# A change to a kernel

A Trainium2 kernel in raw Bass. Each change is traced through the code before it is run; then its result is given, and at the end why.

## The inputs

From the reference program:

~~~python
kernel_name = 'mk_seq_postln_d1_jaxref_r4_8a79c0'
~~~

The reference program's inputs, by name, type and shape:

~~~text
L0_attn_hidden_states: float32 [8, 1024, 256]
L0_attn_w_in: float32 [1024, 256]
L0_attn_w_conv: float32 [512, 1, 4]
L0_attn_w_xproj: float32 [96, 512]
L0_attn_w_dt: float32 [512, 64]
L0_attn_b_dt: float32 [512]
L0_attn_A_log: float32 [512, 16]
L0_attn_D: float32 [512]
L0_attn_w_out: float32 [256, 512]
L0_ffn_W_qkv: float32 [256, 768]
L0_ffn_b_qkv: float32 [768]
L0_ffn_W_gate: float32 [256, 8]
L0_ffn_b_gate: float32 [8]
L0_ffn_W_experts: float32 [8, 256, 256]
L0_ffn_b_experts: float32 [8, 256]
~~~

## The kernel

This version passes the check below. Parts that the changes do not touch are left out, as marked.

~~~python
from contextlib import ExitStack
import concourse.bass as bass
from concourse import mybir
F32 = mybir.dt.float32
BF16 = mybir.dt.bfloat16
F32R = mybir.dt.float32r
ALU = mybir.AluOpType
ACT = mybir.ActivationFunctionType
AX = mybir.AxisListType
P = 128
NB = 8
T = 1024
TT = T // P
H = 256
KH = H // P
DIN = 512
M = DIN // P
NS = 16
R = 64
KC = 4
PAD = KC - 1
HALF = 512
HEADS = 16
HD = H // HEADS
E = 8
QR = 6 * HD
# ... lines 27 to 32 stand in the diff
    return bass.ds(start, n)
def layer_norm_stats(dve, stats, ln, chain, value):
    mean_e, mean_o, dev_e, dev_o = (stats[:, :, i] for i in (1, 4, 2, 5))
    dve.tensor_tensor(ln[:, 0, :], mean_e, mean_o, ALU.add).then_inc(chain, 1)
    dve.tensor_tensor(ln[:, 2, :], mean_e, mean_o, ALU.subtract).then_inc(chain, 1)
    dve.tensor_tensor(ln[:, 1, :], dev_e, dev_o, ALU.add).then_inc(chain, 1)
    dve.wait_ge(chain, value(3))
    dve.scalar_tensor_tensor(out=ln[:, 2, :], in0=ln[:, 2, :], scalar=0.25, in1=ln[:, 2, :],
                             op0=ALU.mult, op1=ALU.mult).then_inc(chain, 1)
    dve.tensor_scalar(ln[:, 0, :], ln[:, 0, :], -0.5, None, ALU.mult).then_inc(chain, 1)
    dve.wait_ge(chain, value(4))
    return dve.scalar_tensor_tensor(out=ln[:, 1, :], in0=ln[:, 1, :], scalar=1.0 / H, in1=ln[:, 2, :],
                                    op0=ALU.mult, op1=ALU.add)
def mamba_phase(nc, d):
    with ExitStack() as ctx:
        def sb(name, shape, dt=F32):
            return ctx.enter_context(nc.sbuf_tensor(name, shape, dt))
        def sem(name):
            return ctx.enter_context(nc.semaphore(name))
        ps = ctx.enter_context(nc.psum_tensor("ps1", [P, 8, HALF], F32))
        def pair(i):
            return ps[:, 2 * i:2 * i + 2, :].rearrange("p a b -> p (a b)")
        w_in = sb("w_in", [P, 2, KH, 2 * DIN], F32R)
        w_xp = sb("w_xp", [P, M, R + 2 * NS])
        w_dt = sb("w_dt", [R, DIN])
        w_out = sb("w_out", [P, M, H])
        w_conv = sb("w_conv", [P, M, KC])
        b_dt = sb("b_dt", [P, M])
        d_col = sb("d_col", [P, M])
# ... lines 62 to 68 stand in the diff
        h_raw = sb("h_raw", [P, M, PAD + T])
        hs = sb("hs", [P, M, T])
# ... lines 71 to 91 stand in the diff
        eps_col = sb("eps_col1", [P, 1])
        rstd = sb("rstd1", [P, TT])
        s_wi = sem("w_in_loaded")
        s_w = sem("weights_loaded1")
        s_const = sem("constants_ready1")
        s_a = sem("a_exp_done")
        s_wh = sem("w_in_high_part")
# ... lines 99 to 112 left out
        s_bcs = sem("bc_split_step")
# ... lines 114 to 116 left out
        s_relu = sem("relu_done")
        s_exp = sem("exp_done")
        s_ln = sem("log_done")
        s_spc = sem("softplus_step")
        s_dl = sem("delta_done")
        s_spp = sem("softplus_step_pool")
# ... lines 123 to 130 stand in the diff
        s_zc = sem("zC_ready")
        s_y = sem("zC_added")
        s_yg = sem("y_gated")
        s_o = sem("out_proj_done")
        s_r = sem("residual_added")
        s_lns = sem("ln1_step")
# ... lines 137 to 142 left out
        TERMS = tuple((k, w, x) for k in range(KH) for w, x in ((0, 0), (0, 1), (1, 0)))
        block = ctx.enter_context(nc.Block())
        UNITS = M // 2 * NS
# ... lines 146 to 150 left out
        def _(sp):
            def load_xT(b):
                for k in range(KH):
                    sp.dma_start(raw_x[k], d["xT"][ds(b, 1), k * P:(k + 1) * P, :].rearrange("o p t -> p (o t)")).then_inc(s_xt, 16)
            def load_x(b):
                sp.dma_start(x_nat[:, :, :], d["x"][ds(b, 1)].rearrange("o (t p) h -> p (o t) h", p=P)).then_inc(s_xn, 16)
            def store_x1(b):
                sp.wait_ge(s_x1, (b + 1) * TT)
                sp.dma_start(d["x1"][ds(b, 1)].rearrange("o (t p) h -> p (o t) h", p=P), x_nat[:, :, :]).then_inc(s_st, 16)
# ... lines 160 to 164 left out
            for dst, src in ((w_conv, d["w_conv"]), (a_col, d["a_log"]), (row_sel, d["row_sel"])):
                sp.dma_start(dst[:, :, :], src).then_inc(s_w, 16)
            for dst, src in ((b_dt, d["b_dt"]), (d_col, d["d"]), (ident, d["ident"])):
                sp.dma_start(dst[:, :], src).then_inc(s_w, 16)
            load_x(0)
            def next_xT(b):
                sp.wait_ge(s_cvd, (b + 1) * (M - 1))
                sp.wait_ge(s_cvpd, b + 1)
                load_xT(b + 1)
            def next_x(b):
# ... lines 175 to 190 stand in the diff
            pool.wait_ge(s_w, WEIGHTS)
            for m in range(M):
                pool.tensor_scalar(d_diag[:, m, :], ident[:, :], d_col[:, m:m + 1], None, ALU.mult).then_inc(s_const, 1)
            pool.wait_ge(s_a, 1)
            pool.tensor_scalar(a_col[:, :, :], a_col[:, :, :], -1.0, None, ALU.mult).then_inc(s_const, 1)
            pool.wait_ge(s_const, CONSTS)
# ... lines 197 to 202 stand in the diff
                    weight = w_conv[:, m, j:j + 1].broadcast_to([P, T])
                    mult = pool.tensor_tensor(tap, h_raw[:, m, j:j + T], weight, ALU.mult)
                    if j:
                        mult.then_inc(s_cvp, 1)
                        pool.wait_ge(s_cvp, at + (2 * j - 1))
                        pool.tensor_tensor(conv[m], conv[m], tap, ALU.add).then_inc(s_cvp if j < KC - 1 else s_cvpd, 1)
                        if j < KC - 1:
                            pool.wait_ge(s_cvp, at + 2 * j)
            def softplus_pool(b):
                m = M - 1
                ones = one_col[:, :].broadcast_to([P, T])
                pool.wait_ge(s_exp, b * M + 1)
                pool.tensor_tensor(sp_d[m], sp_e[m], ones, ALU.add).then_inc(s_spp, 1)
                pool.wait_ge(s_spp, b * 4 + 1)
                pool.tensor_tensor(sp_d[m], sp_d[m], ones, ALU.subtract).then_inc(s_spp, 1)
                pool.wait_ge(s_spp, b * 4 + 2)
                pool.tensor_tensor(sp_d[m], sp_e[m], sp_d[m], ALU.subtract).then_inc(s_spp, 1)
                pool.wait_ge(s_spp, b * 4 + 3)
                pool.wait_ge(s_ln, b * M + 1)
                pool.tensor_tensor(sp_d[m], sp_l[m], sp_d[m], ALU.add).then_inc(s_spp, 1)
                pool.wait_ge(s_spp, b * 4 + 4)
                pool.wait_ge(s_relu, b * M + (m + 1))
                pool.tensor_tensor(delta[:, m, :], delta[:, m, :], sp_d[m], ALU.add).then_inc(s_dlp, 1)
            with pool.Fori(0, NB) as b:
                conv_pool(b)
                softplus_pool(b)
                for m in range(M):
                    if m < M - 1:
# ... lines 231 to 244 stand in the diff
        def _(pe):
            pe.sem_inc(s_y, 2)
            pe.wait_ge(s_ws, 1)
# ... lines 248 to 265 stand in the diff
                mm.then_inc(s_y, 1)
            def d_times_hs(mp, mi, half, first):
                pe.matmul(ps[:, 2 * mi + half, :], d_diag[:, 2 * mp + mi, :],
                          hs[:, 2 * mp + mi, half * HALF:(half + 1) * HALF], start=first, stop=False, skip_group_check=True)
            def in_proj(m, to):
                for half in range(2):
                    for i, (k, w, x) in enumerate(TERMS):
                        mm = pe.matmul(ps[:, 2 * to + half, :], w_in[:, w, k, m * P:(m + 1) * P],
                                       xT[:, x, k, half * HALF:(half + 1) * HALF], start=(i == 0), stop=(i == len(TERMS) - 1))
                mm.then_inc(s_in, 1)
            def out_proj(b):
                for t in range(TT):
                    for m in range(M):
                        mm = pe.matmul(ps[:, (6 if t < 4 else 4) + t % 4 // 2, (t % 2) * H:(t % 2 + 1) * H],
                                       yg[:, m, t * P:(t + 1) * P], w_out[:, m, :], start=(m == 0), stop=(m == M - 1))
                    if t % 4 == 3:
# ... lines 282 to 291 stand in the diff
                    if j:
                        in_proj(m, m)
                pe.wait_ge(s_ev, b * (2 * M) + 3)
                in_proj(M, 0)
                pe.wait_ge(s_ev, b * (2 * M) + 4)
                in_proj(M + 1, 1)
# ... lines 298 to 300 left out
                for j, m in enumerate(CONV_END):
                    pe.wait_ge(s_hs, b * M + (j + 1))
                    for half in range(2):
                        mm = pe.matmul(ps[0:R + 2 * NS, 4 + half, :], w_xp[:, m, :], hs[:, m, half * HALF:(half + 1) * HALF],
                                       start=(j == 0), stop=(j == M - 1))
                mm.then_inc(s_xp, 1)
                pe.wait_ge(s_dt, b + 1)
                for m in range(M):
                    if m in (1, 2):
# ... lines 310 to 315 stand in the diff
                    mm.then_inc(s_dtp, 1)
                pe.wait_ge(s_abs, b * M + 2)
                pe.wait_ge(s_relu, b * M + 2)
                in_proj(M + 2, 0)
                pe.wait_ge(s_abs, b * M + 3)
                pe.wait_ge(s_relu, b * M + 3)
# ... lines 322 to 327 left out
                for mp in range(M // 2):
                    i0 = b * UNITS + mp * NS
                    if not mp:
                        for mi in range(2):
                            pe.wait_ge(s_ev, b * (2 * M) + (M + 3 + mi))
                            for half in range(2):
                                d_times_hs(mp, mi, half, True)
                            if mi == 0:
# ... lines 336 to 377 stand in the diff
                    act.activation(xT[:, 0, k, :], raw_x[k], ACT.Copy).then_inc(s_xh, 1)
            high_x(0)
            act.wait_ge(s_w, WEIGHTS)
            act.activation(a_col[:, :, :], a_col[:, :, :], ACT.Exp).then_inc(s_a, 1)
            act.wait_ge(s_const, CONSTS)
            def gate_silu(b, m):
                act.wait_ge(s_in, b * (2 * M) + (M + m + 1))
                act.activation(s_res[:, m, :], pair(m % 2), ACT.Silu).then_inc(s_ev, 1)
            def conv_silu(b, j):
                act.wait_ge(*((s_cvd, b * (M - 1) + (j + 1)) if j < M - 1 else (s_cvpd, b + 1)))
                act.activation(hs[:, CONV_END[j], :], conv[CONV_END[j]], ACT.Silu).then_inc(s_hs, 1)
# ... lines 389 to 393 left out
            def ln_out(b, first, last):
                act.wait_ge(s_rs, b + 1)
                for t in range(first, last):
                    act.activation(x_nat[:, t, :], x_nat[:, t, :], ACT.Identity, bias=ln[:, 0, t:t + 1]).then_inc(s_xc, 1)
                for t in range(first, last):
                    act.wait_ge(s_xc, b * TT + (t + 1))
                    act.activation(x_nat[:, t, :], x_nat[:, t, :], ACT.Copy, scale=rstd[:, t:t + 1]).then_inc(s_x1, 1)
            def decays(b, mp, n2):
                for k in range(2):
                    i = b * UNITS + n2 * 2 + (mp * NS + k)
                    for mi in range(2):
                        m = 2 * mp + mi
# ... lines 406 to 415 stand in the diff
                    act.activation(h_raw[:, m, PAD:PAD + T], pair(m), ACT.Copy).then_inc(s_ev, 1)
                conv_silu(b, 0)
                conv_silu(b, 1)
                gate_silu(b, 0)
                conv_silu(b, 2)
                gate_silu(b, 1)
# ... lines 422 to 427 stand in the diff
                    act.activation(sp_e[m], pr, ACT.Abs, bias=b_dt[:, m:m + 1]).then_inc(s_abs, 1)
                for m in (M - 1, 0, 1, 2):
                    act.wait_ge(s_abs, b * M + (m + 1))
                    act.activation(sp_e[m], sp_e[m], ACT.Exp, scale=-1.0).then_inc(s_exp, 1)
                for j, m in enumerate((M - 1, 0, 1, 2)):
                    act.wait_ge(s_exp, b * M + (j + 1))
                    act.activation(sp_l[m], sp_e[m], ACT.Ln, bias=one_col[:, :]).then_inc(s_ln, 1)
                gate_silu(b, 2)
                gate_silu(b, 3)
                if not last:
                    act.wait_ge(s_in, (b + 1) * (2 * M))
                    high_x(b + 1)
                act.wait_ge(s_dl, b * (M - 1) + 2)
                with act.Fori(0, NS // 2) as n2:
                    decays(b, 0, n2)
                if not first:
                    inv_std(b - 1)
                act.wait_ge(s_dl, (b + 1) * (M - 1))
                act.wait_ge(s_dlp, b + 1)
                for n2 in range(4):
                    decays(b, 1, n2)
                    if not first:
                        ln_out(b - 1, 2 * n2, 2 * n2 + 2)
                with act.Fori(4, NS // 2) as n2:
                    decays(b, 1, n2)
            batch(0, True, False)
            with act.Fori(1, NB - 1) as b:
                batch(b, False, False)
            batch(NB - 1, False, True)
            inv_std(NB - 1)
            ln_out(NB - 1, 0, TT)
# ... lines 459 to 465 stand in the diff
                    dve.tensor_tensor(xT[:, 1, k, :], raw_x[k], xT[:, 0, k, :], ALU.subtract).then_inc(s_xl, 1)
            dve.wait_ge(s_wi, 16)
            dve.tensor_copy(w_in[:, 0, :, :], raw_w[:, :, :]).then_inc(s_wh, 1)
            dve.wait_ge(s_wh, 1)
            dve.tensor_tensor(w_in[:, 1, :, :], raw_w[:, :, :], w_in[:, 0, :, :], ALU.subtract).then_inc(s_ws, 1)
            low_x(0)
            dve.wait_ge(s_w, WEIGHTS)
            dve.wait_ge(s_const, CONSTS)
            def conv_dve(b):
                for j, m in enumerate(ORDER[1:]):
                    dve.wait_ge(s_ev, b * (2 * M) + (j + 2))
                    dve.tensor_scalar(conv[m], h_raw[:, m, 0:T], w_conv[:, m, 0:1], None, ALU.mult).then_inc(s_cv, 1)
                    for tap in range(1, KC):
                        dve.wait_ge(s_cv, b * ((M - 1) * (KC - 1)) + (j * (KC - 1) + tap))
                        dve.scalar_tensor_tensor(out=conv[m], in0=h_raw[:, m, tap:tap + T], scalar=w_conv[:, m, tap:tap + 1],
                                                 in1=conv[m], op0=ALU.mult, op1=ALU.add)\
                           .then_inc(s_cv if tap < KC - 1 else s_cvd, 1)
            def split_bc(b):
                dve.wait_ge(s_xp, b + 1)
                bc = pair(2)[R:R + 2 * NS, :]
                q = 2 * NS
                dve.tensor_copy(bc_parts[0:q, :], bc).then_inc(s_bcs, 1)
                dve.wait_ge(s_bcs, b * 3 + 1)
                dve.tensor_tensor(bc_rest, bc, bc_parts[0:q, :], ALU.subtract).then_inc(s_bcs, 1)
                dve.wait_ge(s_bcs, b * 3 + 2)
                dve.tensor_copy(bc_mid[:, :], bc_rest).then_inc(s_bcs, 1)
                dve.wait_ge(s_bcs, b * 3 + 3)
                dve.tensor_copy(bc_parts[q:2 * q, :], bc_mid[:, :])
                dve.tensor_tensor(bc_parts[2 * q:3 * q, :], bc_rest, bc_mid[:, :], ALU.subtract).then_inc(s_bc, 1)
            def softplus_end(b):
                for m in range(M):
                    dve.wait_ge(s_abs, b * M + (m + 1))
                    dve.tensor_scalar(delta[:, m, :], pair((m + 3) % M), b_dt[:, m:m + 1], 0.0, ALU.add, ALU.max).then_inc(s_relu, 1)
                tiles = M - 1
                st = b * (3 * tiles)
                for m in range(tiles):
                    dve.wait_ge(s_exp, b * M + (m + 2))
                    dve.tensor_scalar(sp_d[m], sp_e[m], 1.0, -1.0, ALU.add, ALU.add).then_inc(s_spc, 1)
                for m in range(tiles):
                    dve.wait_ge(s_spc, st + (m + 1))
                    dve.tensor_tensor(sp_d[m], sp_e[m], sp_d[m], ALU.subtract).then_inc(s_spc, 1)
                for m in range(tiles):
                    dve.wait_ge(s_spc, st + (tiles + m + 1))
                    dve.wait_ge(s_ln, b * M + (m + 2))
                    dve.tensor_tensor(sp_d[m], sp_l[m], sp_d[m], ALU.add).then_inc(s_spc, 1)
                    dve.wait_ge(s_spc, st + (2 * tiles + m + 1))
                    dve.wait_ge(s_relu, b * M + (m + 1))
                    dve.tensor_tensor(delta[:, m, :], delta[:, m, :], sp_d[m], ALU.add).then_inc(s_dl, 1)
            def residual(b, i):
# ... lines 515 to 517 left out
                dve.tensor_tensor(to, to, pair(3 - i), ALU.add).then_inc(s_r, 1)
            def ln_sums(b, i):
                for t in range(4 * i, 4 * i + 4):
                    dve.wait_ge(s_r, b * 2 + (i + 1))
                    dve.bn_stats(stats[:, t, :], x_nat[:, t, :]).then_inc(s_lns, 1)
            def ln_stats(b):
                dve.wait_ge(s_lns, b * (TT + 5) + TT)
                layer_norm_stats(dve, stats, ln, s_lns, lambda k: b * (TT + 5) + (TT + k)).then_inc(s_ve, 1)
# ... lines 526 to 540 stand in the diff
                for mi in range(2):
                    dve.tensor_tensor(yg[:, 2 * mp + mi, :], s_res[:, 2 * mp + mi, :], pair(mi), ALU.mult).then_inc(s_yg, 1)
            def batch(b, first, last):
                conv_dve(b)
                split_bc(b)
                softplus_end(b)
                if not first:
                    residual(b - 1, 0)
                if not last:
# ... lines 550 to 559 left out
                with dve.Fori(1, NS // 2) as n2:
                    for k in range(2):
                        scan(b, 0, n2 * 2 + k)
# ... lines 563 to 565 left out
                with dve.Fori(1, NS // 2) as n2:
                    for k in range(2):
                        scan(b, 1, n2 * 2 + k)
                gate(b, 1)
            batch(0, True, False)
            with dve.Fori(1, NB - 1) as b:
                batch(b, False, False)
            batch(NB - 1, False, True)
            for i in range(2):
                residual(NB - 1, i)
                ln_sums(NB - 1, i)
            ln_stats(NB - 1)
def attention_phase(nc, d):
    with ExitStack() as ctx:
        def sb(name, shape, dt=F32):
            return ctx.enter_context(nc.sbuf_tensor(name, shape, dt))
        def sem(name):
            return ctx.enter_context(nc.semaphore(name))
        ps = ctx.enter_context(nc.psum_tensor("ps2", [P, 8, HALF], F32))
        def pair(i):
            return ps[:, 2 * i:2 * i + 2, :].rearrange("p a b -> p (a b)")
        GV = H + E
# ... lines 588 to 594 left out
        ident = sb("ident2", [P, P])
# ... lines 596 to 599 left out
        x1T = sb("x1T", [P, 2, KH, T], F32R)
        qk_parts = sb("qk_parts", [P, 3, 2, T], BF16)
        q_st = sb("q_st", [QM, HEADS, T], BF16)
        k_st = sb("k_st", [QM, HEADS, T], BF16)
# ... lines 604 to 613 left out
        probs = sb("probs", [P, TT, T])
# ... lines 615 to 620 left out
        o_sb = sb("o_sb", [P, T // QUARTERS])
# ... lines 622 to 686 left out
        EARLY = tuple(u for u in range(13, EU) if u % 2 or u in (16, 20, 22, 24, 26, 28))
        EBANK = tuple((u + 4) % 8 if u < 8 else 4 + u % 3 for u in range(EU))
        EPREV = tuple(max((v for v in range(u) if EBANK[v] == EBANK[u]), default=None) for u in range(EU))
        TERMS = tuple((k, w, x) for k in range(KH) for w, x in ((0, 0), (0, 1), (1, 0)))
        block = ctx.enter_context(nc.Block())
        @block.sync
        def _(sp):
            def load_x(b):
                sp.dma_start(x_in[:, :, :], d["x1"][ds(b, 1)].rearrange("o (t p) h -> p (o t) h", p=P)).then_inc(s_x, 16)
            load_x(0)
            sp.dma_start(ident[:, :], d["ident"]).then_inc(s_wq, 16)
# ... lines 698 to 701 left out
            for dst, src in ((b_e, d["b_e"]), (b_vg, d["b_vg"].broadcast_to([P, GV]))):
                sp.dma_start(dst[:, :], src).then_inc(s_w, 16)
            sp.dma_start(low[:, :, :], d["low"]).then_inc(s_w, 16)
            sp.sem_inc(s_done, 16)
            sp.sem_inc(s_md, 16)
            sp.sem_inc(s_qst[0], 16)
            sp.sem_inc(s_qst[1], 16)
# ... lines 709 to 720 left out
            def max_rows(b, h):
                sp.wait_ge(s_mr, b * HEADS + h + 2)
                for part in range(3):
                    sp.dma_start(q_st[QR + part:QR + part + 1, ds(h, 1), :].rearrange("p o (c q) -> p (o c) q", q=P),
                                 m_rows[part * TT:(part + 1) * TT, :]).then_inc(s_md, 16)
            def store_out(b):
                sp.wait_ge(s_y, (b + 1) * TT)
                sp.dma_start(d["out"][ds(b, 1)].rearrange("o (t p) h -> p (o t) h", p=P), att[:, :, :]).then_inc(s_done, 16)
            store_parts(0)
            load_stacks(0)
            with sp.Fori(0, NB - 1) as b:
# ... lines 732 to 734 left out
                with sp.Fori(1, HEADS) as h:
# ... lines 736 to 740 left out
            with sp.Fori(0, HEADS) as h:
                max_rows(NB - 1, h)
            store_out(NB - 1)
            sp.wait_ge(s_done, (NB + 1) * 16)
        @block.gpsimd
        def _(pool):
            pool.sem_inc(s_pv, TT)
            pool.sem_inc(s_pa, 4)
# ... lines 749 to 757 left out
            with pool.Fori(0, NB) as b:
                for i in range(EU // 2):
# ... lines 760 to 764 left out
                    for e in range(2):
                        pool.wait_ge(s_pa, done + e)
                        pool.tensor_tensor(to, to, scaled[:, i % 2, e, :], ALU.add).then_inc(s_pa, 1)
                with pool.Fori(0, HEADS) as h:
                    pool.wait_ge(s_ve, (b + 1) * TT)
                    for first, last in ((0, 5), (5, TT)):
                        pool.wait_ge(s_pv, (b * HEADS + h) * TT + last)
                        pool.tensor_copy(v_h[:, first:last, 0:HD], v_all[:, first:last, ds(h * HD, HD)]).then_inc(s_vh, 1)
        @block.tensor
        def _(pe):
            pe.wait_ge(s_wq, 16 * 3)
            def head(stack, rows, h, first, n):
                return stack[0:rows, ds(h, 1), first:first + n].rearrange("p o c -> p (o c)")
            def scores(b, h, qt, half):
# ... lines 779 to 781 left out
                mm = pe.matmul(ps[:, 2 * (qt % 2) + half, :], head(q_st, QR, h, qt * P, P),
                               head(k_st, QR, h, half * HALF, HALF), start=True, stop=True)
                if half == 1:
                    mm.then_inc(s_sc, 1)
            def turn_max(b, h, normalised):
                pe.wait_ge(s_nm, normalised + 1)
                pe.wait_ge(s_mp, b * HEADS + h + 1)
                pe.transpose(ps[0:3 * TT, 7, 0:P], m_parts[:, :, :].rearrange("p c t -> p (c t)"), ident[:, :]).then_inc(s_mt, 1)
            def scores_t(b, h, kt, half):
# ... lines 791 to 794 left out
                pe.matmul(ps[:, 4 + half, :], head(k_st, QM, h, kt * P, P),
                          head(q_st, QM, h, half * HALF, HALF), start=True, stop=True).then_inc(s_st, 1)
            def weigh_v(b, h, kt):
# ... lines 798 to 803 left out
                n = T // QUARTERS
                for j in range(QUARTERS):
                    mm = pe.matmul(ps[VC * j:VC * (j + 1), 6, 0:n], v_h[:, kt, :], probs[:, kt, j * n:(j + 1) * n],
                                   start=(kt == 0), stop=(kt == TT - 1), skip_group_check=True)
                mm.then_inc(s_pv, 1)
            def turn_o(b, h, turned=False):
# ... lines 810 to 814 left out
                for i in range(2):
                    mm = pe.transpose(ps[:, 7, i * P:(i + 1) * P], o_sb[:, i * P:(i + 1) * P], ident[:, :])
                mm.then_inc(s_ot, 1)
            def turn_x(b, k):
                pe.wait_ge(s_x, (b + 1) * 16)
                pe.wait_ge(s_mx, b * (HEADS * TT) + 2)
                for t in range(TT):
                    mm = pe.transpose(ps[:, 2 * k + t // 4, (t % 4) * P:(t % 4 + 1) * P],
                                      x_in[:, t, k * P:(k + 1) * P], ident[:, :])
                mm.then_inc(s_xt, 1)
            def qk_proj(b, mt, half):
# ... lines 826 to 829 left out
                for i, (k, w, x) in enumerate(TERMS):
                    mm = pe.matmul(ps[:, 2 * (mt % 2) + half, :], w_qk[:, w, k, mt * P:(mt + 1) * P],
                                   x1T[:, x, k, half * HALF:(half + 1) * HALF], start=(i == 0), stop=(i == len(TERMS) - 1))
                if half == 1:
                    mm.then_inc(s_qk, 1)
            def v_proj(b, t):
# ... lines 836 to 839 left out
                for i, (k, w, x) in enumerate(TERMS):
                    mm = pe.matmul(ps[:, t % 4, 0:GV], x1T[:, x, k, t * P:(t + 1) * P], w_vg[:, w, k, :],
                                   start=(i == 0), stop=(i == len(TERMS) - 1))
                mm.then_inc(s_v, 1)
# ... lines 844 to 862 left out
            def heads(b, more):
# ... lines 864 to 866 left out
                with pe.Fori(1, HEADS - PRE) as h:
# ... lines 868 to 881 left out
            def experts(b):
                for t in range(4, TT):
                    v_proj(b, t)
                for t in range(TT):
                    for e2 in range(E // 2):
# ... lines 887 to 893 left out
                        for i, (k, w, x) in enumerate(TERMS):
                            mm = pe.matmul(ps[:, EBANK[u], :], x1T[:, x, k, t * P:(t + 1) * P],
                                           w_e[:, w, k, e2 * 2 * H:(e2 + 1) * 2 * H], start=(i == 0), stop=(i == len(TERMS) - 1))
                        mm.then_inc(s_ex, 1)
# ... lines 898 to 906 left out
                    if t == 1:
# ... lines 908 to 910 left out
                        for q in range(TT):
                            mm = pe.transpose(ps[0:E, q // 4, (q % 4) * P:(q % 4 + 1) * P], comb[:, q, :], ident[:, :])
                        mm.then_inc(s_cbt, 1)
                    if t == 2:
# ... lines 915 to 917 left out
                        for q in range(TT):
                            mm = pe.matmul(ps[:, q // 2, (q % 2) * H:(q % 2 + 1) * H], combT[:, q * P:(q + 1) * P],
                                           b_e[:, :], start=True, stop=True)
                        mm.then_inc(s_eb, 1)
# ... lines 922 to 934 left out
            with pe.Fori(0, NB - 1) as b:
                heads(b, True)
                experts(b + 1)
            heads(NB - 1, False)
        @block.scalar
        def _(act):
            act.sem_inc(s_p, 2)
            act.sem_inc(s_mr, 1)
            act.sem_inc(s_o, 1)
            act.wait_ge(s_w, WEIGHTS)
            act.activation(w_vg[:, 0, :, :], raw_vg, ACT.Copy).then_inc(s_wa, 1)
            act.activation(w_e[:, 0, :, :], raw_e, ACT.Copy).then_inc(s_wa, 1)
            act.wait_ge(s_const, CONSTS)
            def exp_unit(b, h, kt, half):
# ... lines 949 to 951 left out
                act.activation(probs[:, kt, half * HALF:(half + 1) * HALF], ps[:, 4 + half, :], ACT.Exp,
                               scale=HD ** -0.5).then_inc(s_p, 1)
            def take_o(b, h):
# ... lines 955 to 957 left out
                act.activation(o_sb[:, :], ps[:, 6, 0:T // QUARTERS], ACT.Copy).then_inc(s_o, 1)
            def take_max(b, h):
# ... lines 960 to 962 left out
                act.activation(m_rows[:, :], ps[0:3 * TT, 7, 0:P], ACT.Copy).then_inc(s_mr, 1)
# ... lines 964 to 971 left out
            def heads(b):
                step(b, 0, False, True)
                with act.Fori(1, HEADS - 1) as h:
# ... lines 975 to 982 left out
            def ln_out(b, first, last):
                act.wait_ge(s_rs, b + 1)
                for t in range(first, last):
                    act.activation(att[:, t, :], att[:, t, :], ACT.Identity, bias=ln[:, 0, t:t + 1]).then_inc(s_yc, 1)
                for t in range(first, last):
                    act.wait_ge(s_yc, b * TT + (t + 1))
                    act.activation(att[:, t, :], att[:, t, :], ACT.Copy, scale=rstd[:, t:t + 1]).then_inc(s_y, 1)
            def experts(b, late):
# ... lines 991 to 993 left out
                for u in range(1, EU, 2):
# ... lines 995 to 997 left out
                    for e in range(2):
                        mul = act.activation(scaled[:, i % 2, e, :], ps[:, EBANK[u], e * H:(e + 1) * H], ACT.Copy,
                                             scale=comb[:, u // 4, 2 * (u % 4) + e:2 * (u % 4) + e + 1])
                    mul.then_inc(s_ec, 1)
                    if u == 7:
                        act.wait_ge(s_cbt, b + 1)
                        act.activation(combT, pair(0)[0:E, :], ACT.Copy).then_inc(s_cbe, 1)
# ... lines 1005 to 1012 left out
            with act.Fori(0, NB - 1) as b:
                heads(b)
                experts(b + 1, b)
            heads(NB - 1)
            inv_std(NB - 1)
            ln_out(NB - 1, 0, TT)
        @block.vector
        def _(dve):
            dve.sem_inc(s_mx, 2)
            dve.sem_inc(s_ot, 1)
            dve.sem_inc(s_nm, 1)
            dve.wait_ge(s_wq, 16 * 3)
            def take_x(b, k):
                dve.wait_ge(s_xt, b * KH + (k + 1))
                dve.tensor_copy(x1T[:, 0, k, :], pair(k)).then_inc(s_xh, 1)
                dve.wait_ge(s_xh, b * KH + (k + 1))
                dve.tensor_tensor(x1T[:, 1, k, :], pair(k), x1T[:, 0, k, :], ALU.subtract).then_inc(s_xte, 1)
            def split_qk(b, mt):
# ... lines 1031 to 1035 left out
                dve.tensor_scalar(part[0], pair(mt % 2), bias, None, ALU.add).then_inc(s_sp, 1)
                dve.wait_ge(s_sp, at + 1)
                dve.scalar_tensor_tensor(out=pair(mt % 2), in0=pair(mt % 2), scalar=bias, in1=part[0],
                                         op0=ALU.add, op1=ALU.subtract).then_inc(s_sp, 1)
                dve.wait_ge(s_sp, at + 2)
                dve.tensor_copy(part[1], pair(mt % 2)).then_inc(s_sp, 1)
                dve.wait_ge(s_sp, at + 3)
                dve.tensor_tensor(part[2], pair(mt % 2), part[1], ALU.subtract).then_inc(s_parts, 1)
# ... lines 1044 to 1062 left out
            def take_max(b, h, qt, before):
# ... lines 1064 to 1068 left out
                dve.tensor_reduce(neg_max[:, qt:qt + 1], pair(qt % 2), AX.X, ALU.max, negate=True).then_inc(s_mx, 1)
            def normalise(b, h):
                g = b * HEADS + h
                o = ps[:, 7, 0:2 * P].rearrange("p (i j c) -> p i j c", i=2, c=VC)
                to = att[:, :, ds(h * HD, HD)].rearrange("p (j i) c -> p i j c", i=2)
# ... lines 1074 to 1076 left out
                dve.tensor_tensor(to, o[:, :, :, 0:HD], r_sum[:, :, :, :].broadcast_to([P, 2, QUARTERS, HD]),
                                  ALU.mult).then_inc(s_nm, 1)
# ... lines 1079 to 1083 left out
            def heads(b, more):
                dve.wait_ge(s_done, (b + 1) * 16)
                step(b, 0, False)
                with dve.Fori(1, HEADS - PRE) as h:
# ... lines 1088 to 1103 left out
            def add_experts(b, first, last):
# ... lines 1105 to 1107 left out
                dve.tensor_tensor(att[:, first:last, :], att[:, first:last, :], acc[:, first:last, :], ALU.add).then_inc(s_at, 1)
            def ln_sums(b, first, last):
                for t in range(first, last):
# ... lines 1111 to 1115 left out
            def take_v(b, t):
                dve.wait_ge(s_v, b * TT + (t + 1))
                v = ps[:, t % 4, :]
                dve.tensor_tensor(v_all[:, t, :], v[:, 0:H], b_vg[:, 0:H], ALU.add)
                dve.tensor_tensor(gate[:, t, :], v[:, H:GV], b_vg[:, H:GV], ALU.add).then_inc(s_ve, 1)
            def experts(b, late):
# ... lines 1122 to 1127 left out
                dve.tensor_tensor(gate[:, :, :], gate[:, :, :], g_one[:, 0, :].unsqueeze(2).broadcast_to([P, TT, E]),
                                  ALU.subtract).then_inc(s_gl, 1)
                dve.wait_ge(s_ge, b + 1)
                dve.tensor_reduce(g_one[:, 1, :], gate[:, :, :], AX.X, ALU.add).then_inc(s_g, 1)
# ... lines 1132 to 1134 left out
                dve.tensor_tensor(gate[:, :, :], gate[:, :, :], g_one[:, 2, :].unsqueeze(2).broadcast_to([P, TT, E]),
                                  ALU.mult).then_inc(s_g, 1)
                dve.wait_ge(s_g, at + 4)
                other = gate[:, :, :].unsqueeze(2).broadcast_to([P, TT, E, E])
                own = gate[:, :, :].unsqueeze(3).broadcast_to([P, TT, E, E])
# ... lines 1140 to 1142 left out
                dve.tensor_tensor(g_cmp[:, 0, :, :, :], g_cmp[:, 0, :, :, :],
                                  low[:, :, :].unsqueeze(1).broadcast_to([P, TT, E, E]), ALU.mult).then_inc(s_g, 1)
                dve.wait_ge(s_g, at + 6)
                dve.tensor_tensor(g_cmp[:, 0, :, :, :], g_cmp[:, 0, :, :, :], g_cmp[:, 1, :, :, :], ALU.add).then_inc(s_g, 1)
                dve.wait_ge(s_g, at + 7)
                dve.tensor_reduce(g_cmp[:, 1, :, :, 0], g_cmp[:, 0, :, :, :], AX.X, ALU.add).then_inc(s_rk, 1)
                dve.wait_ge(s_rk, b + 1)
                dve.scalar_tensor_tensor(out=comb[:, :, :], in0=g_cmp[:, 1, :, :, 0], scalar=1.5, in1=gate[:, :, :],
                                         op0=ALU.is_lt, op1=ALU.mult).then_inc(s_cb, 1)
                def join(t):
# ... lines 1153 to 1156 left out
                    dve.tensor_tensor(acc[:, t, :], acc[:, t, :], x_in[:, t, :], ALU.add).then_inc(s_fa, 1)
                for t in range(TT):
                    if late is not None and t < 4:
                        add_experts(late, 2 * t, 2 * t + 2)
                    for e2 in range(E // 2):
                        u = t * (E // 2) + e2
                        if e2 % 2 == 0:
                            i = b * (EU // 2) + u // 2
                            bank = ps[:, EBANK[u], :]
                            dve.wait_ge(s_ex, b * EU + (u + 1))
                            if e2 == 0:
# ... lines 1168 to 1170 left out
                                dve.tensor_scalar(acc[:, t, :], bank[:, 0:H], comb[:, t, 0:1], None, ALU.mult).then_inc(s_es, 1)
                            else:
                                dve.wait_ge(s_ea, i)
                                dve.scalar_tensor_tensor(out=acc[:, t, :], in0=bank[:, 0:H], scalar=comb[:, t, 2 * e2:2 * e2 + 1],
                                                         in1=acc[:, t, :], op0=ALU.mult, op1=ALU.add).then_inc(s_es, 1)
# ... lines 1176 to 1178 left out
                        if e2 % 2 == 0:
                            dve.wait_ge(s_es, i + 1)
                            dve.scalar_tensor_tensor(out=acc[:, t, :], in0=bank[:, H:2 * H], scalar=comb[:, t, 2 * e2 + 1:2 * e2 + 2],
                                                     in1=acc[:, t, :], op0=ALU.mult, op1=ALU.add).then_inc(s_ea, 1)
# ... lines 1183 to 1188 left out
                    if t == 2:
                        dve.wait_ge(s_eb, b + 1)
                        for to, first, last in ((x_in, 4, 6), (x_in, 6, 8), (x_in, 3, 4), (acc, 2, 3), (acc, 0, 2)):
# ... lines 1192 to 1195 left out
                            to = to[:, first:last, :].rearrange("p t h -> p (t h)")
                            bias = ps[:, first // 2, (first % 2) * H:(first % 2 + last - first) * H]
                            dve.tensor_tensor(to, to, bias, ALU.add).then_inc(s_eba, 1)
# ... lines 1199 to 1213 left out
            with dve.Fori(0, NB - 1) as b:
                heads(b, True)
                experts(b + 1, b)
            heads(NB - 1, False)
            for i in range(4):
                add_experts(NB - 1, 2 * i, 2 * i + 2)
                ln_sums(NB - 1, 2 * i, 2 * i + 2)
            ln_stats(NB - 1)
# ... lines 1222 to 1224 left out
def kernel(**inputs):
    import ml_dtypes
    import numpy as np
    import concourse.bacc as bacc
    from concourse.bass_utils import run_bass_kernel_spmd
    a = {k: np.asarray(v) for k, v in inputs.items()}
    x = a["L0_attn_hidden_states"]
    def per_channel(v):
# ... lines 1233 to 1240 stand in the diff
        "x": x, "xT": x.transpose(0, 2, 1),
        "w_in": a["L0_attn_w_in"].T, "w_xp": a["L0_attn_w_xproj"].T, "w_dt": a["L0_attn_w_dt"].T,
# ... lines 1243 to 1249 stand in the diff
        "low": low,
    }
    nc = bacc.Bacc("TRN2", target_bir_lowering=False, num_devices=1)
    maps, d = {}, {}
    for name, v in arrays.items():
        v = np.ascontiguousarray(v)
        maps["in_" + name] = v
# ... lines 1257 to 1262 stand in the diff
    return r.results[0]["out"]
~~~

## The check

Each version is built for the chip and then run in the instruction-level simulator with its race detector on. The run must end, and the outputs must be finite and agree with the reference within bounds. A version can fail by a data race, a semaphore race, a deadlock, NaN or inf, wrong values, a read of memory that it has not written, or a refusal by the build. The simulator fills memory that was never written with NaN and refuses most reads of bytes that still belong to an earlier tile.

## Change 1, to the kernel above

~~~diff
--- before.py
+++ after.py
@@ -27,6 +27,7 @@
 QPART = (0, 0, 1, 1, 0, 2)
 KPART = (0, 1, 0, 1, 2, 0)
 QM = QR + 3
+CRING = 4
 VC = 32
 EPS = 1e-5
 def ds(start, n):
@@ -62,7 +63,7 @@
         a_col = sb("a_col", [P, M, NS])
         ident = sb("ident1", [P, P])
         d_diag = sb("d_diag", [P, M, P])
-        row_sel = sb("row_sel", [3 * 2 * NS, 2 * NS, P], BF16)
+        row_sel = sb("row_sel", [3 * 2 * NS, NS, P], BF16)
         one_col = sb("one_col1", [P, 1])
         xT = sb("xT", [P, 2, KH, T], F32R)
         x_nat = sb("x_nat", [P, TT, H])
@@ -71,21 +72,21 @@
         s_res = sb("s_res", [P, M, T])
         bc_parts = sb("bc_parts", [3 * 2 * NS, T], BF16)
         bc_mid = sb("bc_mid", [2 * NS, T], BF16)
-        sp_x = sb("sp_x", [P, 2, T])
         delta = sb("delta", [P, M, T])
         u = sb("u", [P, M, T])
-        dt, bc_rest = u[0:R, 0, :], u[0:2 * NS, 1, :]
+        dt, bc_rest, bc_full = u[0:R, 0, :], u[0:2 * NS, 1, :], u[R:R + 2 * NS, 2, :]
         dA = sb("dA", [P, 2, T])
         raw_w = dA
         raw_x = [h_raw[:, k, PAD:PAD + T] for k in range(KH)]
-        dBx = sb("dBx", [P, 2, T])
+        sp_t = sb("sp_t", [P, 2, T])
         z = sb("z", [P, 2, T])
         zC = sb("zC", [P, 2, T])
-        c_rows = sb("c_rows", [P, 2, T])
-        conv = (z[:, 0, :], z[:, 1, :], dBx[:, 0, :], dBx[:, 1, :])
+        c_rows = sb("c_rows", [P, CRING, T])
+        sp_x = c_rows[:, CRING - 2:CRING, :]
+        conv = (z[:, 0, :], z[:, 1, :], sp_t[:, 0, :], sp_t[:, 1, :])
         sp_e = (dA[:, 0, :], dA[:, 1, :], zC[:, 0, :], zC[:, 1, :])
-        sp_l = (c_rows[:, 0, :], c_rows[:, 1, :], sp_x[:, 0, :], sp_x[:, 1, :])
-        sp_d = (dBx[:, 0, :], dBx[:, 1, :], z[:, 0, :], z[:, 1, :])
+        sp_l = (h_raw[:, 2, PAD:PAD + T], h_raw[:, 3, PAD:PAD + T], sp_x[:, 0, :], sp_x[:, 1, :])
+        sp_d = (sp_t[:, 0, :], sp_t[:, 1, :], z[:, 0, :], z[:, 1, :])
         yg = sb("yg", [P, M, T])
         stats = sb("stats1", [P, TT, 6])
         ln = sb("ln1", [P, 3, TT])
@@ -123,8 +124,9 @@
         s_dlp = sem("delta_done_pool")
         s_u = sem("u_done")
         s_b = sem("b_rows_ready")
-        s_c = sem("c_rows_ready")
-        s_cs = sem("c_rows_taken")
+        s_cf = sem("c_full_ready")
+        s_cw = sem("c_written")
+        s_cl = tuple(sem(f"c_row_loaded{k}") for k in range(CRING))
         s_da = sem("dA_ready")
         s_dbx = sem("dBx_ready")
         s_z = sem("z_ready")
@@ -175,16 +177,36 @@
                 store_x1(b)
                 sp.wait_ge(s_st, (b + 1) * 16)
                 load_x(b + 1)
+            def c_to_all(b):
+                sp.wait_ge(s_cf, b + 1)
+                sp.dma_start(d["c"], bc_full[NS:2 * NS, :]).then_inc(s_cw, 16)
+                sp.wait_ge(s_cw, (b + 1) * 16)
+                def load_row(mp, g, k):
+                    i = b * UNITS + g * CRING + (mp * NS + k)
+                    sp.wait_ge(s_zc, i * 2 + 2)
+                    sp.dma_start(c_rows[:, k, :], d["c"][ds(g * CRING + k, 1), :].broadcast_to([P, T])).then_inc(s_cl[k], 16)
+                for k in range(CRING):
+                    if k == CRING - 2:
+                        sp.wait_ge(s_dl, (b + 1) * (M - 1))
+                        sp.wait_ge(s_dlp, b + 1)
+                    load_row(0, 0, k)
+                for mp in range(M // 2):
+                    with sp.Fori(1 - mp, NS // CRING) as g:
+                        for k in range(CRING):
+                            load_row(mp, g, k)
             next_xT(0)
+            c_to_all(0)
             with sp.Fori(0, NB - 2) as b:
                 next_xT(b + 1)
+                c_to_all(b + 1)
                 next_x(b)
+            c_to_all(NB - 1)
             next_x(NB - 2)
             store_x1(NB - 1)
             sp.wait_ge(s_st, NB * 16)
         @block.gpsimd
         def _(pool):
-            pool.sem_inc(s_zc, 4)
+            pool.sem_inc(s_zc, 8)
             pool.memset(h_raw[:, :, 0:PAD], 0.0).then_inc(s_const, 1)
             pool.memset(one_col[:, :], 1.0).then_inc(s_const, 1)
             pool.memset(eps_col[:, :], EPS).then_inc(s_const, 1)
@@ -197,6 +219,7 @@
             def conv_pool(b):
                 m = ORDER[0]
                 at = b * (2 * KC - 3)
+                pool.wait_ge(s_zc, b * (2 * UNITS) + 8)
                 pool.wait_ge(s_ev, b * (2 * M) + 1)
                 for j in range(KC):
                     tap = sp_x[:, j % 2, :] if j else conv[m]
@@ -231,14 +254,16 @@
                         pool.wait_ge(s_dl, b * (M - 1) + (m + 1))
                     else:
                         pool.wait_ge(s_dlp, b + 1)
+                    if m == 2:
+                        pool.wait_ge(s_cw, (b + 1) * 16)
                     pool.tensor_tensor(u[:, m, :], delta[:, m, :], hs[:, m, :], ALU.mult).then_inc(s_u, 1)
                 for mp in range(M // 2):
-                    with pool.Fori(0, NS // 2) as n2:
-                        for k in range(2):
-                            i = b * UNITS + n2 * 2 + (mp * NS + k)
+                    with pool.Fori(0, NS // CRING) as n4:
+                        for k in range(CRING):
+                            i = b * UNITS + n4 * CRING + (mp * NS + k)
                             for mi in range(2):
                                 pool.wait_ge(s_z, i * 2 + (mi + 3))
-                                pool.wait_ge(s_cs, i + 2)
+                                pool.wait_ge(s_cl[k], (b * (UNITS // CRING) + n4 + mp * (NS // CRING)) * 16 + 16)
                                 pool.wait_ge(s_y, i * 2 + (mi + 1))
                                 pool.tensor_tensor(zC[:, mi, :], z[:, mi, :], c_rows[:, k, :], ALU.mult).then_inc(s_zc, 1)
         @block.tensor
@@ -248,18 +273,14 @@
             def sel_of(n):
                 return row_sel[:, ds(n, 1), :].rearrange("p o c -> p (o c)")
             def rows(i, n):
-                pe.wait_ge(s_dbx, i * 2 + 2)
-                for half in range(2):
-                    mm = pe.matmul(ps[:, 4 + half, :], sel_of(n), bc_parts[:, half * HALF:(half + 1) * HALF],
-                                   start=True, stop=True)
-                mm.then_inc(s_b, 1)
-                pe.wait_ge(s_cs, i + 1)
-                for half in range(2):
-                    mm = pe.matmul(ps[:, 6 + half, :], sel_of(n + NS), bc_parts[:, half * HALF:(half + 1) * HALF],
-                                   start=True, stop=True)
-                mm.then_inc(s_c, 1)
+                for mi in range(2):
+                    pe.wait_ge(s_z, i * 2 + (mi + 1))
+                    for half in range(2):
+                        mm = pe.matmul(ps[:, 4 + 2 * mi + half, :], sel_of(n), bc_parts[:, half * HALF:(half + 1) * HALF],
+                                       start=True, stop=True)
+                    mm.then_inc(s_b, 1)
             def add(i, mi, first=False, last=False):
-                pe.wait_ge(s_zc, i * 2 + (mi + 5))
+                pe.wait_ge(s_zc, i * 2 + (mi + 9))
                 for half in range(2):
                     mm = pe.matmul(ps[:, 2 * mi + half, :], ident[:, :], zC[:, mi, half * HALF:(half + 1) * HALF],
                                    start=first, stop=last, skip_group_check=True)
@@ -282,10 +303,10 @@
                         mm.then_inc(s_o, 1)
             def first_in_proj(b):
                 pe.wait_ge(s_xl, (b + 1) * KH)
-                pe.wait_ge(s_dbx, b * (2 * UNITS) + 2)
+                pe.wait_ge(s_z, b * (2 * UNITS) + 1)
                 in_proj(ORDER[0], ORDER[0])
             def batch(b, first, last):
-                pe.wait_ge(s_cs, b * UNITS + 1)
+                pe.wait_ge(s_z, b * (2 * UNITS) + 2)
                 for j, m in enumerate(ORDER):
                     if j == 2 and not first:
                         pe.wait_ge(s_yg, b * M)
@@ -310,6 +331,7 @@
                         pe.wait_ge(s_ev, b * (2 * M) + (M + m))
                     if m == M - 1:
                         pe.wait_ge(s_bcs, b * 3 + 2)
+                        pe.wait_ge(s_cf, b + 1)
                     for half in range(2):
                         mm = pe.matmul(ps[:, 2 * ((m + 3) % M) + half, :], w_dt[:, m * P:(m + 1) * P],
                                        dt[:, half * HALF:(half + 1) * HALF], start=True, stop=True)
@@ -336,42 +358,40 @@
                                 if not first:
                                     pe.wait_ge(s_r, b * 2)
                                 rows(i0, 0)
-                                rows(i0 + 1, 1)
                     else:
                         for n in range(6):
+                            rows(i0 + n + 1, n + 1)
                             for mi in range(2):
                                 if n == 0:
                                     pe.wait_ge(s_yg, b * M + (mi + 1))
                                 add(i0 + n, mi, first=(n == 0))
-                                if mi == 0:
-                                    rows(i0 + n + 2, n + 2)
                             if 1 <= n <= 4:
                                 d_times_hs(mp, (n - 1) // 2, (n - 1) % 2, False)
                     with pe.Fori(3 if mp else 0, NS // 2 - 1) as n2:
                         for k in range(2):
                             n = n2 * 2 + k
+                            rows(i0 + n + 1, n + 1)
                             add(i0 + n, 0)
-                            rows(i0 + n + 2, n + 2)
                             add(i0 + n, 1)
                     for n in (NS - 2, NS - 1):
-                        if mp and n == NS - 1 and not last:
+                        if n == NS - 2:
+                            rows(i0 + n + 1, n + 1)
+                        elif not mp:
+                            rows(i0 + n + 1, 0)
+                        elif not last:
                             first_in_proj(b + 1)
-                        add(i0 + n, 0, last=(n == NS - 1))
-                        if not mp:
-                            rows(i0 + n + 2, n + 2 - NS)
-                        add(i0 + n, 1, last=(n == NS - 1))
+                        for mi in range(2):
+                            add(i0 + n, mi, last=(n == NS - 1))
             first_in_proj(0)
             batch(0, True, False)
             with pe.Fori(1, NB - 1) as b:
                 batch(b, False, False)
             batch(NB - 1, False, True)
             pe.wait_ge(s_yg, NB * M)
-            pe.wait_ge(s_dbx, NB * 2 * UNITS + 2)
-            pe.wait_ge(s_cs, NB * UNITS + 1)
+            pe.wait_ge(s_z, NB * 2 * UNITS + 2)
             out_proj(NB - 1)
         @block.scalar
         def _(act):
-            act.sem_inc(s_cs, 1)
             def high_x(b):
                 for k in range(KH):
                     act.wait_ge(s_xt, (b + 1) * (16 * KH))
@@ -406,10 +426,6 @@
                         act.wait_ge(s_z, i * 2 + (mi + 1))
                         act.activation(dA[:, mi, :], delta[:, m, :], ACT.Exp,
                                        scale=a_col[:, m, ds(n2 * 2 + k, 1)]).then_inc(s_da, 1)
-                        if mi == 0:
-                            act.wait_ge(s_c, i + 1)
-                            act.wait_ge(s_zc, i * 2 + 2)
-                            act.activation(c_rows[:, k, :], pair(3), ACT.Copy).then_inc(s_cs, 1)
             def batch(b, first, last):
                 for j, m in enumerate(ORDER):
                     act.wait_ge(s_in, b * (2 * M) + (j + 1))
@@ -422,6 +438,8 @@
                 conv_silu(b, 3)
                 act.wait_ge(s_xp, b + 1)
                 act.activation(dt, pair(2)[0:R, :], ACT.Copy).then_inc(s_dt, 1)
+                act.wait_ge(s_bcs, b * 3 + 2)
+                act.activation(bc_full, pair(2)[R:R + 2 * NS, :], ACT.Copy).then_inc(s_cf, 1)
                 for m in range(M):
                     act.wait_ge(s_dtp, b * M + (m + 1))
                     pr = pair((m + 3) % M)
@@ -459,7 +477,6 @@
         @block.vector
         def _(dve):
             dve.sem_inc(s_z, 2)
-            dve.sem_inc(s_dbx, 2)
             def low_x(b):
                 for k in range(KH):
                     dve.wait_ge(s_xh, b * KH + (k + 1))
@@ -526,15 +543,14 @@
             def scan(b, mp, n):
                 i = b * UNITS + n + mp * NS
                 dve.wait_ge(s_u, b * M + (2 * mp + 2))
-                dve.wait_ge(s_b, i + 1)
                 for mi in range(2):
-                    dve.wait_ge(s_z, i * 2 + (mi + 1))
-                    dve.tensor_tensor(dBx[:, mi, :], u[:, 2 * mp + mi, :], pair(2), ALU.mult).then_inc(s_dbx, 1)
+                    dve.wait_ge(s_b, i * 2 + (mi + 1))
+                    dve.tensor_tensor(pair(2 + mi), u[:, 2 * mp + mi, :], pair(2 + mi), ALU.mult).then_inc(s_dbx, 1)
                 for mi in range(2):
-                    dve.wait_ge(s_dbx, i * 2 + (mi + 3))
+                    dve.wait_ge(s_dbx, i * 2 + (mi + 1))
                     dve.wait_ge(s_da, i * 2 + (mi + 1))
-                    dve.wait_ge(s_zc, i * 2 + (mi + 3))
-                    dve.tensor_tensor_scan(z[:, mi, :], dA[:, mi, :], dBx[:, mi, :], 0.0,
+                    dve.wait_ge(s_zc, i * 2 + (mi + 7))
+                    dve.tensor_tensor_scan(z[:, mi, :], dA[:, mi, :], pair(2 + mi), 0.0,
                                            ALU.mult, ALU.add).then_inc(s_z, 1)
             def gate(b, mp):
                 dve.wait_ge(s_y, b * (M * NS) + ((mp + 1) * 2 * NS + 2))
@@ -1233,8 +1249,8 @@
         v = v.reshape((M, P) + v.shape[1:])
         return np.moveaxis(v, 0, 1)
     qkv, bq = a["L0_ffn_W_qkv"], a["L0_ffn_b_qkv"]
-    row_sel = np.zeros((3, 2 * NS, 2 * NS, P), np.float32)
-    for n in range(2 * NS):
+    row_sel = np.zeros((3, 2 * NS, NS, P), np.float32)
+    for n in range(NS):
         row_sel[:, n, n, :] = 1.0
     low = np.broadcast_to(np.tril(np.ones((E, E), np.float32), -1), (P, E, E))
     arrays = {
@@ -1243,7 +1259,7 @@
         "w_out": a["L0_attn_w_out"].T, "w_conv": per_channel(a["L0_attn_w_conv"][:, 0, :]),
         "b_dt": per_channel(a["L0_attn_b_dt"]), "d": per_channel(a["L0_attn_D"]),
         "a_log": per_channel(a["L0_attn_A_log"]),
-        "ident": np.eye(P, dtype=np.float32), "row_sel": row_sel.reshape(3 * 2 * NS, 2 * NS, P).astype(ml_dtypes.bfloat16),
+        "ident": np.eye(P, dtype=np.float32), "row_sel": row_sel.reshape(3 * 2 * NS, NS, P).astype(ml_dtypes.bfloat16),
         "w_qk": qkv[:, 0:2 * H], "w_vg": np.concatenate([qkv[:, 2 * H:], a["L0_ffn_W_gate"]], axis=1),
         "b_qk": bq[0:2 * H].reshape(2 * KH, P).T, "b_vg": np.concatenate([bq[2 * H:], a["L0_ffn_b_gate"]])[None, :],
         "w_e": a["L0_ffn_W_experts"].transpose(1, 0, 2).reshape(H, E * H), "b_e": a["L0_ffn_b_experts"],
@@ -1257,6 +1273,7 @@
         d[name] = nc.dram_tensor("in_" + name, v.shape, mybir.dt.from_np(v.dtype), kind="ExternalInput").ap()
     d["out"] = nc.dram_tensor("out", (NB, T, H), F32, kind="ExternalOutput").ap()
     d["x1"] = nc.dram_tensor("x1_scratch", (NB, T, H), F32, kind="Internal").ap()
+    d["c"] = nc.dram_tensor("c_scratch", (NS, T), F32, kind="Internal").ap()
     d["qk"] = nc.dram_tensor("qk_scratch", (3, 2 * KH * P, T), BF16, kind="Internal").ap()
     build(nc, d)
     r = run_bass_kernel_spmd(nc, [maps], core_ids=[0])
~~~

### Trace

**Step 1. The hunks.**
- Constants: CRING = 4.
- row_sel is halved to [96, NS, P].
- Buffers: standalone sp_x goes; bc_full = u[64:96, 2, :]; dBx becomes sp_t; c_rows has 4 slots; sp_x is c_rows slots 2 and 3; sp_l[0] and sp_l[1] move to h_raw[:, 2] and h_raw[:, 3].
- Semaphores: s_c and s_cs go; s_cf, s_cw and s_cl[0..3] arrive.
- sync: c_to_all writes DRAM "c" and loads broadcast rows.
- gpsimd: s_zc starts at 8; new waits in conv_pool, before u[2] and in the zC loop.
- tensor: rows() writes the B row into pair(2) and pair(3); add waits +9; new waits on s_z and s_cf.
- scalar: the c_rows copy goes; a bc_full copy arrives.
- vector: the s_dbx seed goes; the product is made in place in pair(2+mi), and the scan reads it.
- Host: row_sel and the DRAM scratch "c".

**Step 2. SBUF space.** Freed: sp_x 8 KiB, row_sel 4 KiB. Added: c_rows 8 KiB. The total shrinks.

**Step 3. Does rows() overwrite a pair still being scanned?** It waits `s_z, i * 2 + (mi + 1)`. s_z is seeded with 2. After scan(i-1, mi) it is 2 + 2(i-1) + mi + 1 = 2i + mi + 1. At i=0 the waits are 1 and 2, met by the seed. At i=17, mi=1 the wait is 36, which is scan 16's second increment. The same-bank reader is finished before PE writes.

**Step 4. Vector side.** s_b rises once per mi, so `s_b, i * 2 + (mi + 1)` names exactly that row. s_dbx now starts at 0, and the scan's `i * 2 + (mi + 1)` matches its product. z reuse waits s_zc 2i+mi+7; the seed of 8 plus 2(i-1)+mi+1 gives that value. At i=0 it asks for 7 and 8, and the seed covers both. dA reuse still goes through s_z.

**Step 5. Operand legality.** The product has one PSUM input (the pair) and one SBUF input (u); the scan has dA in SBUF and the pair in PSUM. The Trainium skill's PSUM page allows at most one PSUM tensor input per VectorE instruction and 4-byte writes. Both hold with F32.

**Step 6. PE unit coverage.** mp=0: rows(i0,0), then the loop n=0..13 issues rows 1..14, n=14 issues 15, and n=15 issues rows(i0+16, 0). mp=1: n=0..5 issues 1..6, Fori(3,7) issues 7..14, n=14 issues 15. Each unit is issued once. Could rows(i+1) before add(i) form a cycle? rows(i+1) needs scan i, which needs rows(i) and zC(i-1). zC(i-1) needs adds through i-2, all already issued. No cycle. add waits s_zc 2i+mi+9 = 8 + 2i + mi + 1, matching zC(i, mi).

**Step 7. The C ring.** load_row for unit i waits s_zc 2i+2. The slot's previous user is i-4, whose second multiply gives 8+2(i-4)+2 = 2i+2. For i=4 that is 10, zC(0, 1). For the last, b=7, i=255, it is 512, unit 251. Both mi readers are finished. The pool's wait on s_cl[k]: eight loads per batch, UNITS // CRING = 8, and (8b + n4 + 4mp + 1)·16 is that load. Can a later load fill the count early, the hazard of the DMA page for a shared semaphore? The next load on slot k needs zC of the previous one, which already waited for the full 16. One is in flight per semaphore.

**Step 8. sp_x inside the ring.** conv_pool(b) writes slots 2 and 3 after `s_zc, b * (2 * UNITS) + 8`, every earlier zC. ACT writes sp_l[2] and sp_l[3] there after the convolution, through s_cvpd and the projections. SP guards k=2 with s_dl (b+1)·3 and s_dlp b+1, the last reads of sp_l on vector and gpsimd. Slots 0 and 1 have no alias left, so their early load is free.

**Step 9. sp_l in h_raw 2 and 3.** Were the convolution reads finished? ACT waited for s_cvd and s_cvpd in conv_silu before writing Ln. raw_x uses channels 0 and 1 only, so the next xT load does not touch these. ACT rewrites h_raw in the next batch after waiting `s_dl, (b + 1) * (M - 1)`, which covers the vector reads.

**Step 10. bc_full.** ACT reads pair(2)[64:96] after s_bcs 3b+2, vector's second and last PSUM read of it, so no collision there. PE overwrites pair(2) for m=3 after both s_bcs and s_cf. The bytes u[64:96, 2] were last read by vector's products of the previous batch, finished before that engine posted this batch's s_bcs. The pool overwrites u[2] only after s_cw, when the DMA has read it. dt and bc_rest lie in u[0] and u[1].

**Step 11. DRAM "c".** Written, then `sp.wait_ge(s_cw, (b + 1) * 16)`, then read. Could batch b+1's write hit row reads still in flight? s_cf of b+1 follows vector's gate(b,1), which waits for all s_y, hence all zC, hence every s_cl. The rows are 80:96 of u, i.e. bc_full[16:32], the C part. row_sel now marks partitions n of each 32-block for n<16, the B part.

**Step 12. Does SP block anything while in c_to_all?** next_xT(b) is issued before c_to_all(b), so high_x(b+1), which ACT waits for before its decays, has its load. c_to_all(b) ends after unit 27's zC. next_x(b-1) follows; it waits for ln_out(b-1), done during decays(b,1), and its load serves residual(b) in batch b+1. For the last: c_to_all(7), then next_x(6), then residual(7) finds x. The pool's s_cw wait is met early, before any load_row wait. No cycle.

**Step 13. Bank handover.** first_in_proj waits only s_z 64b+1, enough for pair(2) but not pair(3). ORDER is not printed. The old code waited there on s_dbx (pair 2's reader) and put s_cs (pair 3's) later, which fits ORDER[0]=2. batch() then waits 64b+2, and so does the final out_proj at NB·64+2. The waits for first-batch pair reuse are left out, but rows() targeted the same banks 4 to 7 at the same point before.

**Step 14. Removed waits.** PE's s_cs and s_dbx waits are replaced by s_z. ACT's s_zc wait went with its copy and reappears in load_row. In the printed lines no reader of s_c or s_cs remains.

**Step 15. Weighing.** Every count checked matches its seed, and each alias has a closing wait. The riskiest new access is the DMA into c_rows slots 2 and 3 while they serve as sp_x, closed by `sp.wait_ge(s_dlp, b + 1)` with the s_dl wait. The remaining doubt is ORDER and the unprinted waits. The forecast is that the version passes.

Verdict before the run: it passes the check (chance of passing: 86 in 100).

### Result

The version passed the check.

## Why change 1 passed

A near version failed with a semaphore race:

~~~text
SemaphoreRace: Pool (I-667) waits for semaphore $134 c_row_loaded >= 16, which can be met by SP (I-73) (incremented it to 16) and also by SP (I-81) (incremented it to 64): on hardware the wait may pass after either.
~~~

From that version to this one:

~~~diff
--- before.py
+++ after.py
@@ -127,5 +127,5 @@
         s_cf = sem("c_full_ready")
         s_cw = sem("c_written")
-        s_cl = sem("c_row_loaded")
+        s_cl = tuple(sem(f"c_row_loaded{k}") for k in range(CRING))
         s_da = sem("dA_ready")
         s_dbx = sem("dBx_ready")
@@ -185,5 +185,5 @@
                     i = b * UNITS + g * CRING + (mp * NS + k)
                     sp.wait_ge(s_zc, i * 2 + 2)
-                    sp.dma_start(c_rows[:, k, :], d["c"][ds(g * CRING + k, 1), :].broadcast_to([P, T])).then_inc(s_cl, 16)
+                    sp.dma_start(c_rows[:, k, :], d["c"][ds(g * CRING + k, 1), :].broadcast_to([P, T])).then_inc(s_cl[k], 16)
                 for k in range(CRING):
                     if k == CRING - 2:
@@ -220,4 +220,5 @@
                 m = ORDER[0]
                 at = b * (2 * KC - 3)
+                pool.wait_ge(s_zc, b * (2 * UNITS) + 8)
                 pool.wait_ge(s_ev, b * (2 * M) + 1)
                 for j in range(KC):
@@ -263,5 +264,5 @@
                             for mi in range(2):
                                 pool.wait_ge(s_z, i * 2 + (mi + 3))
-                                pool.wait_ge(s_cl, i * 16 + 16)
+                                pool.wait_ge(s_cl[k], (b * (UNITS // CRING) + n4 + mp * (NS // CRING)) * 16 + 16)
                                 pool.wait_ge(s_y, i * 2 + (mi + 1))
                                 pool.tensor_tensor(zC[:, mi, :], z[:, mi, :], c_rows[:, k, :], ALU.mult).then_inc(s_zc, 1)
~~~

The version passes. The easiest place to break was the C ring: up to four `load_row` DMAs can be in flight, because `s_zc` starts at 8 and the first four loads ask only for 2, 4, 6 and 8.

The near version let all four increment one `s_cl`, and the pool waited `i * 16 + 16`. The message says that the wait for 16 can be met by an SP DMA that brings the count to 16 and by another that brings it to 64. So the count did not name the row that had landed. The Trainium skill's DMA page supports this: engines finish independently, two DMAs in flight on one semaphore can fill each other's count, and each in-flight slot needs its own semaphore.

Here `then_inc(s_cl[k], 16)` gives each slot a semaphore. The next load on slot k waits `s_zc, i * 2 + 2`, which is 8 + 2(i-4) + 2, the second multiply of unit i-4. That multiply itself waited for the slot's full count, so only one load per semaphore is outstanding. The pool's threshold (8b + n4 + 4mp + 1)·16 counts the loads of that slot alone.

The alias of slots 2 and 3 with `sp_x` is kept by SP's waits on `s_dl` and `s_dlp`, and by `pool.wait_ge(s_zc, b * (2 * UNITS) + 8)`. The near version lacked that pool wait, but its message names only the race on `c_row_loaded`, so the run does not show what the wait adds. No version without SP's waits on `s_dl` and `s_dlp` is shown.

On a chip. No chip run of this version is shown, and a pass in the simulator leaves that open.

The trace in hindsight. The forecast was right. Step 7 decided it: it asked whether a later load could fill the count early and closed that with one load in flight per semaphore, the very fault of the near version. Recounted, 10 for i=4, 512 for i=255 and the threshold all hold. Step 13 rested on a guess, that `ORDER[0]` is 2, and on left-out waits; the pass settles for the simulator that the handover of pair(3) is ordered, but does not print `ORDER`.

To carry over. When a ring of buffers is filled by several DMAs in flight and its reader waits for one slot at a time, check that each slot has its own completion semaphore and that the next load into a slot waits for a reader that had itself waited for the slot's full count.
